# A change to a kernel

A Trainium2 kernel in raw Bass. Each change is traced through the code before it is run; then its result is given, and at the end why.

## The inputs

From the reference program:

~~~python
kernel_name = 'mk_gnn_preln_d1_gnn_r64_02fad3'
_drawn_inputs = setup_inputs
def setup_inputs(seed: int=0):
    np.random.seed(seed)
    _w = jnp.asarray
    def _rec_inputs():
        import jax
        import jax.numpy as jnp
        _gk = jax.random.key(seed)
        x = -0.000929 + 1 * jax.random.normal(jax.random.fold_in(_gk, 1), (100000, 32), jnp.float32)
        src = jax.random.randint(jax.random.fold_in(_gk, 2), (25000,), 0, 100000, jnp.int32)
        dst = jax.random.randint(jax.random.fold_in(_gk, 3), (25000,), 0, 100000, jnp.int32)
        _o = jnp.argsort(dst, stable=True)
        src = src[_o]
        dst = dst[_o]
        edge_attr_4 = 0.00086875 + 0.999764 * jax.random.normal(jax.random.fold_in(_gk, 11), (25000, 4), jnp.float32)
        edge_attr_8 = jax.random.uniform(jax.random.fold_in(_gk, 12), (25000, 8), jnp.float32, 0.0, 1)
        return (x, src, dst, edge_attr_4, edge_attr_8)
    x, src, dst, edge_attr_4, edge_attr_8 = _rec_inputs()
    def _L0_gnn_setup():
        import jax, jax.numpy as jnp
        import numpy as np
        N = 512
        E = 8192
        MUL = 8
        NB = 8
        HR = 64
        NTP = 4 * MUL * MUL
        AVG_NEI = 16.0
        INV_SQRT3 = 1.0 / np.sqrt(3.0)
        ALPHA = 1.0 / np.sqrt(2.0 * MUL)
        key = jax.random.key(seed)
        ks = jax.random.split(key, 12)
        h = jax.random.normal(ks[0], (N, 4 * MUL), jnp.float32)
        edge_index = jax.random.randint(ks[1], (2, E), 0, N)
        edge_sh = jax.random.normal(ks[2], (E, 4), jnp.float32)
        edge_radial = jax.random.uniform(ks[3], (E, NB), jnp.float32)
        def lin(k, fi, fo):
            return (jax.random.normal(k, (fi, fo), jnp.float32) / np.sqrt(fi)).astype(jnp.float32)
        W1 = lin(ks[4], NB, HR)
        b1 = jnp.zeros((HR,), jnp.float32)
        W2 = lin(ks[5], HR, HR)
        b2 = jnp.zeros((HR,), jnp.float32)
        W3 = lin(ks[6], HR, NTP)
        b3 = jnp.zeros((NTP,), jnp.float32)
        Ws = jax.random.normal(ks[7], (MUL, MUL), jnp.float32)
        Wv = jax.random.normal(ks[8], (MUL, MUL), jnp.float32)
        return dict(h=h, edge_index=edge_index, edge_sh=edge_sh, edge_radial=edge_radial, n_atoms=N, W1=W1, b1=b1, W2=W2, b2=b2, W3=W3, b3=b3, Ws=Ws, Wv=Wv)
    _L0_gnn_all = _L0_gnn_setup()
    _L0_gnn_in = {k: v for k, v in _L0_gnn_all.items() if k in ('W1', 'b1', 'W2', 'b2', 'W3', 'b3', 'Ws', 'Wv')}
    del _L0_gnn_all
    return {'x': x, 'src': src, 'dst': dst, 'edge_attr_4': edge_attr_4, 'edge_attr_8': edge_attr_8, 'L0_gnn_W1': _L0_gnn_in['W1'], 'L0_gnn_b1': _L0_gnn_in['b1'], 'L0_gnn_W2': _L0_gnn_in['W2'], 'L0_gnn_b2': _L0_gnn_in['b2'], 'L0_gnn_W3': _L0_gnn_in['W3'], 'L0_gnn_b3': _L0_gnn_in['b3'], 'L0_gnn_Ws': _L0_gnn_in['Ws'], 'L0_gnn_Wv': _L0_gnn_in['Wv']}
def setup_inputs(seed=0):
    import zlib
    import numpy as np
    out = dict(_drawn_inputs(seed))
    spreads = {'L0_gnn_b1': (0.0, 0.8), 'L0_gnn_b2': (0.0, 2.0), 'L0_gnn_b3': (0.0, 2.0)}
    factors = {'edge_attr_4': 3.787,
     'edge_attr_8': 8.0,
     'L0_gnn_W1': 4.731,
     'L0_gnn_W2': 4.337,
     'L0_gnn_W3': 3.972,
     'L0_gnn_Ws': 8.0,
     'L0_gnn_Wv': 6.018}
    for name, (base, spread) in spreads.items():
        noise = np.random.default_rng([zlib.crc32(name.encode()), seed]).standard_normal(out[name].shape)
        drawn = base * np.exp(spread * noise) if base else spread * noise
        out[name] = jnp.asarray(drawn.astype(out[name].dtype))
    for name, factor in factors.items():
        out[name] = (out[name] * factor).astype(out[name].dtype)
    return out
~~~

## The kernel

This version passes the check below. Parts that the changes do not touch are left out, as marked.

~~~python
import numpy as np
import concourse.bass as bass
from concourse import mybir
from contextlib import ExitStack
def gnn_layer(nc, x, src, dst, edge_sh, edge_radial, W1, b1, W2, b2, W3, b3, Ws, Wv, out):
    f32, bf16, i32 = mybir.dt.float32, mybir.dt.bfloat16, mybir.dt.int32
    ALU = mybir.AluOpType
    ACT = mybir.ActivationFunctionType
    X = mybir.AxisListType.X
    ds = bass.ds
    P = 128
    N, D = x.shape
    E = src.shape[0]
    MUL = Ws.shape[0]
    NB, HR = W1.shape
    NTP = W3.shape[1]
    EPS = 1e-5
    SCALE = float(1.0 / np.sqrt(2.0 * MUL) / np.sqrt(16.0))
    INV_SQRT3 = float(1.0 / np.sqrt(3.0))
    SELF = float(1.0 / np.sqrt(MUL))
    R = 16
    FULL = N // (P * R)
    CH = [(c * P * R, P, R) for c in range(FULL)]
# ... lines 24 to 28 left out
    NCH = len(CH)
    XS = 8
    DBODY = 8
    DLOOP = FULL // DBODY
    T = E // P
    TAIL = E - T * P
    UT, BT = 8, 4
    NU = T // UT
    NQ = 2 * NU + 1
    assert T + 1 == NU * UT + BT and TAIL > 0
    EARLY = NU // 2
    assert EARLY * 4 == FULL
    DR = D + 1
    BW = BT * P
    HL = (NU // 2 - 2) // 2
    NS = 4
# ... lines 45 to 50 left out
    with ctx:
        def sb(name, shape, dt=f32):
            return ctx.enter_context(nc.sbuf_tensor(name, shape, dt))
        def sem(name):
            return ctx.enter_context(nc.semaphore(name))
        ident = sb("ident", [P, P])
        center = sb("center", [P, P])
# ... lines 58 to 60 left out
        w1big = sb("w1big", [P, 4, P])
# ... lines 62 to 78 left out
        xin = sb("xin", [P, XS, R * D])
        oc = sb("oc", [P, XS, R * D])
        xTs = sb("xTs", [P, 2, R * D])
        rT = sb("rT", [P, 2, R * D])
        sqT = sb("sqT", [P, 2, R * D])
        nstd = sb("nstd", [P, 2, R])
        nrstd = sb("nrstd", [P, 2, R])
        src_slot = [sb(f"src_slot{i}", [P, UT], i32) for i in range(3)]
        xg = [sb(f"xg{i}", [P, UT * D]) for i in range(3)]
# ... lines 88 to 112 left out
        first = sb("first", [P, BT])
# ... lines 114 to 116 left out
        ps = ctx.enter_context(nc.psum_tensor("ps", [P, 8 * 512], f32))
        def bank(b, n=1):
            return ps[:, b * 512:(b + n) * 512]
        psXT = [bank(0), bank(1)]
        psXC = [bank(2), bank(3)]
        psY = [bank(4), bank(5)]
        psV = [bank(6)[:, 0:R], bank(7)[:, 0:R]]
        psTP = [bank(0, 2), bank(2, 2)]
        psMLP = bank(4)
        psER = bank(5)[:, 0:P]
        psDT = bank(6)
        psSUM = bank(7)[:, 0:BT * DR]
        names = """selfw_zero zeroed w_loaded selfw_loaded selfw_scaled selfw_placed pool_const dve_const b3_split b3_placed
            spare_stored landed dst_pad dst_loaded dst_cast sh_loaded
            xT_ready xT_copied xc_ready rs_done v_ready y_ready std_done rstd_done y_used o_done
            gsum_done gc_done gsq_done gvar_done gstd_done grstd_done h_done
            erT_ready erT_copied l1_ready x1_done l2_ready x2_done
            dot_done coef_done tp_ready prod_done red_done outer_done msg_done
# ... lines 135 to 137 left out
        x_loaded = [sem(f"x_loaded{i}") for i in range(XS)]
# ... lines 139 to 142 left out
        def rows(ap, c, base):
            _, p, r = CH[min(base, NCH - 1)]
            r0 = c * (P * R) if base < FULL else CH[base][0]
            return ap[ds(r0, p * r), :].rearrange("(p r) d -> p (r d)", p=p), p, r * D
        def unit_slot(odd):
            return 1 if odd else 2
        def unit_count(half, odd):
            return half + (EARLY // 2 + 1 if odd else 1)
        block = ctx.enter_context(nc.Block())
        @block.sync
        def _(sp):
            def load_src(u, slot):
                sp.dma_start(src_slot[slot][:, :], src_main[:, ds(u * UT, UT)]).then_inc(src_loaded[slot], 16)
            def load_er(u, slot):
                sp.dma_start(er[slot][:, 0:UT * NB], er_main[:, ds(u * UT * NB, UT * NB)])\
                  .then_inc(er_loaded[slot], 16)
            def load_x(c, base):
                if base >= XS:
                    sp.wait_ge(s["o_done"], c - XS + 1)
                v, p, n = rows(x_v, c, base)
                sp.dma_start(xin[0:p, base % XS, 0:n], v).then_inc(x_loaded[base % XS], 16)
            def store(c, base):
                sp.wait_ge(s["o_done"], c + 1)
                v, p, n = rows(out, c, base)
                sp.dma_start(v, oc[0:p, base % XS, 0:n]).then_inc(stored[base % XS], 16)
            lt = T - NU * UT
            for c in range(2):
# ... lines 170 to 175 left out
            for g in range(4):
                sp.dma_start(wself[g * D:(g + 1) * D, g * D:(g + 1) * D], wself32[:, :]).then_inc(s["selfw_placed"], 16)
            sp.wait_ge(s["zeroed"], 1)
            for k in range(UT):
                sp.wait_ge(s["xT_ready"], k + 1)
                if k < 4:
                    load_x(k + 4, k + 4)
                if k == 0:
                    for h in range(2):
                        sp.dma_start(b3f[:, h * NTP:(h + 1) * NTP], b3.rearrange("(a n) -> a n", a=1)).then_inc(s["w_loaded"], 16)
                        sp.dma_start(w3blk[h * HR:(h + 1) * HR, h * NTP:(h + 1) * NTP], W3).then_inc(s["w_loaded"], 16)
                if k == 1:
                    for h in range(2):
                        sp.dma_start(w2blk[h * HR:(h + 1) * HR, h * HR:(h + 1) * HR], W2).then_inc(s["w_loaded"], 16)
                        sp.dma_start(b1col[h * HR:(h + 1) * HR, :], b1.rearrange("(n a) -> n a", a=1)).then_inc(s["w_loaded"], 16)
                        sp.dma_start(b2col[h * HR:(h + 1) * HR, :], b2.rearrange("(n a) -> n a", a=1)).then_inc(s["w_loaded"], 16)
                if k == 2:
                    sp.dma_start(dst_i[:, 0:T], dst_main).then_inc(s["dst_loaded"], 16)
                    sp.dma_start(sh_all[:, 0:T * 4], sh_main).then_inc(s["sh_loaded"], 16)
                sp.dma_start(w1big[k * NB:(k + 1) * NB, k // 2, (k % 2) * HR:(k % 2 + 1) * HR], W1)\
                  .then_inc(s["w_loaded"], 16)
            load_src(EARLY + 1, 2)
            load_er(0, 0)
            load_er(1, 1)
            sp.dma_start(er[2][:, 0:lt * NB], er_main[:, NU * UT * NB:T * NB]).then_inc(s["erlast_loaded"], 16)
            sp.dma_start(er[2][0:TAIL, lt * NB:(lt + 1) * NB], edge_radial[T * P:E, :]).then_inc(s["erlast_loaded"], 16)
            sp.dma_start(sh_all[0:TAIL, T * 4:T * 4 + 4], edge_sh[T * P:E, :]).then_inc(s["sh_loaded"], 16)
            sp.wait_ge(s["dst_pad"], 1)
            sp.dma_start(dst_i[0:TAIL, T:T + 1], dst[T * P:E].rearrange("(n a) -> n a", a=1)).then_inc(s["dst_loaded"], 16)
            sp.dma_start(out[N:N + BT * P, :].rearrange("(p r) d -> p (r d)", p=P), spare0[:, :]).then_inc(s["spare_stored"], 16)
            def node_pass(i, first):
                for k in range(DBODY):
                    c = i * DBODY + k
# ... lines 209 to 231 left out
            def edge_pass(v, half, odd, tiles):
                for h in range(2):
                    sp.wait_ge(s["erT_ready"], 2 * v + h + 1)
                    load_er(2 * v + 2 + h, h)
                slot = unit_slot(odd)
                if tiles:
                    sp.wait_ge(gathered[slot], unit_count(half, odd) * 16 * UT)
                if tiles == UT:
                    load_src(EARLY + 3 + v, slot)
                elif tiles:
                    sp.dma_start(src_slot[slot][:, 0:lt], src_main[:, NU * UT:T]).then_inc(src_loaded[slot], 16)
                    sp.dma_start(src_slot[slot][0:TAIL, lt:lt + 1], src[T * P:E].rearrange("(n a) -> n a", a=1))\
                      .then_inc(src_loaded[slot], 16)
# ... lines 245 to 254 left out
        def _(pool):
# ... lines 256 to 259 left out
            def gather(t, slot):
                pool.indirect_dma_start(xg[slot][:, t * D:(t + 1) * D], None, x,
                                        bass.IndirectOffsetOnAxis(ap=src_slot[slot][:, t:t + 1], axis=0))\
                    .then_inc(gathered[slot], 16)
            def gather_early(i, first):
                for slot in range(2):
                    pool.wait_ge(src_loaded[slot], 16 * (i + 1))
                    if not first:
                        pool.wait_ge(s["gc_done"], 2 * i + slot - 1)
                        pool.nop(nofuse=True)
                    for t in range(UT):
                        gather(t, slot)
# ... lines 272 to 286 left out
            def scatter(q, k):
                pool.wait_ge(s["idx_done"], q + 1)
                if k != 0:
                    pool.wait_ge(s["scattered"], q * 16 * BT)
                pool.nop(nofuse=True).then_inc(s["landed"], 1)
                for a in range(BT):
                    pool.indirect_dma_start(out, bass.IndirectOffsetOnAxis(ap=idx_i[:, k % NS, a:a + 1], axis=0),
                                            sums[:, k % NS, a * DR:a * DR + D], None, compute_op=ALU.add)\
                        .then_inc(s["scattered"], 16)
            def edge_pass(v, half, odd, first, tiles):
                slot, nodd = unit_slot(1 - odd), 1 - odd
                if tiles:
                    pool.wait_ge(src_loaded[slot], 16 * unit_count(half + odd, nodd) + (16 if tiles < UT else 0))
                    pool.wait_ge(s["gc_done"], EARLY + v + 1)
                    pool.nop(nofuse=True)
                for k in range(4):
                    for t in (2 * k, 2 * k + 1):
                        if t < tiles:
                            gather(t, slot)
                    scatter(4 * v + k, k if first else k + 4)
            for k in range(XS):
                pool.wait_ge(stored[k], 16 * len(range(k, NCH, XS)))
            pool.wait_ge(s["spare_stored"], 16)
            edge_pass(0, 0, 0, True, UT)
# ... lines 311 to 318 left out
        def _(act):
            def copy_xT(c, base):
                _, p, r = CH[base]
                n = r // 4 * P if base >= FULL else R * D
                act.wait_ge(s["xT_ready"], c + 1)
                if base >= 2:
                    act.wait_ge(s["xc_ready"], c - 1)
                act.activation(xTs[:, base % 2, 0:n], psXT[base % 2][:, 0:n], ACT.Copy).then_inc(s["xT_copied"], 1)
            def relu_square(c, base):
                _, p, r = CH[base]
                n = r // 4 * P if base >= FULL else R * D
                act.wait_ge(s["xc_ready"], c + 1)
                if base >= 2:
                    act.wait_ge(s["y_ready"], c - 1)
                act.activation(sqT[:, base % 2, 0:n], psXC[base % 2][:, 0:n], ACT.Square)
                act.activation(rT[:, base % 2, 0:n], psXC[base % 2][:, 0:n], ACT.Relu).then_inc(s["rs_done"], 1)
            def node_std(c, base):
                _, p, r = CH[base]
                act.wait_ge(s["v_ready"], c + 1)
                if base >= 2:
                    act.wait_ge(s["rstd_done"], c - 1)
                act.activation(nstd[0:p, base % 2, 0:r], psV[base % 2][0:p, 0:r], ACT.Sqrt,
                               bias=epscol[0:p, :]).then_inc(s["std_done"], 1)
            def feat_square(n, w=UT * D):
                act.wait_ge(s["gc_done"], n + 1)
                act.activation(gsq[:, 0:w], gc[:, 0:w], ACT.Square).then_inc(s["gsq_done"], 1)
            def feat_std(n, w=UT):
                act.wait_ge(s["gvar_done"], n + 1)
                act.activation(gstd[:, 0:w], gvar[:, 0:w], ACT.Sqrt, bias=epscol[:, :], scale=1.0 / D)\
                   .then_inc(s["gstd_done"], 1)
# ... lines 349 to 351 left out
                with nc.allow_non_contiguous_dma(reason="64 weights"):
                    act.dma_start(wself32[MUL + i:D:3, MUL + i:D:3], Wv).then_inc(s["selfw_loaded"], 16)
            act.wait_ge(s["dve_const"], 1)
            def node_step(c, base, i, feats=True):
                if base < NCH:
                    copy_xT(c, base)
                if 1 <= base <= NCH:
                    relu_square(c - 1, base - 1)
                if 2 <= base <= NCH + 1:
                    node_std(c - 2, base - 2)
                if feats and base % 4 == 1:
                    feat_square(2 * i + base % 8 // 4)
                if feats and base % 4 == 3:
                    feat_std(2 * i + base % 8 // 4)
            for k in range(DBODY):
                node_step(k, k, 0)
                if k == 6:
                    act.wait_ge(s["b3_split"], 1)
                    act.dma_start(b3rows[1:2, :], b3mid[:, :]).then_inc(s["b3_placed"], 16)
                    act.dma_start(b3rows[2:3, :], b3lo[:, :]).then_inc(s["b3_placed"], 16)
# ... lines 372 to 376 left out
            def mlp_in(u, k):
                act.wait_ge(s["erT_ready"], u + 1)
                if k > 0:
                    act.wait_ge(s["l1_ready"], u)
                act.activation(erT[:, :], psER, ACT.Copy).then_inc(s["erT_copied"], 1)
            def mlp_one(u, k, w=4 * P):
                act.wait_ge(s["l1_ready"], u + 1)
                if k > 0:
                    act.wait_ge(s["l2_ready"], u)
                act.activation(x1[:, 0:w], psMLP[:, 0:w], ACT.Silu, bias=b1col[:, :]).then_inc(s["x1_done"], 1)
            def mlp_two(u, k, w=4 * P):
                act.wait_ge(s["l2_ready"], u + 1)
                if k > 1:
                    act.wait_ge(s["tp_ready"], 2 * u - 2)
                act.activation(x2[:, k % 2, 0:w], psMLP[:, 0:w], ACT.Silu, bias=b2col[:, :]).then_inc(s["x2_done"], 1)
            def copy_sums(q, k):
                act.wait_ge(s["sum_ready"], q + 1)
                if k >= NS:
                    act.wait_ge(s["landed"], q - NS + 2)
                act.activation(sums[:, k % NS, :], psSUM, ACT.Copy).then_inc(s["sums_done"], 1)
            def dst_col(q, k):
                if k >= NS:
                    act.wait_ge(s["sq_done"], q - NS + 1)
                act.activation(dcol[:, k % NS, :], dst_f[:, ds(q * BT, BT)], ACT.Copy).then_inc(s["dcol_done"], 1)
            def dst_square(q, k):
                act.wait_ge(s["dT_ready"], q + 1)
# ... lines 403 to 421 left out
                    m = act.activation(e[:, o], dsq[:, o], ACT.Relu, bias=onecol[:, :], scale=-1.0,
                                       accum_out=lcnt[:, k % NS, b:b + 1])
                m.then_inc(s["eq_done"], 1)
            act.wait_ge(s["dst_cast"], 1)
            dst_col(0, 0)
            dst_col(1, 1)
            act.wait_ge(s["w_loaded"], 16 * (2 + 8 + UT))
            mlp_in(0, 0)
            mlp_one(0, 0)
# ... lines 431 to 437 left out
            def edge_pass(v, first, last):
                n = EARLY + 1 + v
                for h in range(2):
                    u, k = 2 * v + h, (h if first else h + 4)
                    q, kq = 2 * u, 2 * k
                    end = last and h == 1
                    if h == 0 and not first:
                        feat_std(n - 1)
                    if not end:
                        mlp_in(u + 2, k + 2)
                    if not (first and h == 0):
                        copy_sums(q - 1, kq - 1)
                    dst_square(q + 1, kq + 1)
                    if not end:
                        mlp_one(u + 2, k + 2, 2 * P if last else 4 * P)
                        dst_col(q + 3, kq + 3)
                    dst_equal(q + 1, kq + 1)
                    if h == 1:
                        feat_square(n, BT * D if last else UT * D)
                    copy_sums(q, kq)
                    dst_square(q + 2, kq + 2)
                    if not end:
                        mlp_two(u + 2, k + 2, 2 * P if last else 4 * P)
                        dst_col(q + 4, kq + 4)
                    dst_equal(q + 2, kq + 2)
# ... lines 463 to 468 left out
            copy_sums(NQ - 1, NQ - 1)
        @block.tensor
        def _(pe):
            def transposes(c, base):
                _, p, r = CH[base]
                pe.wait_ge(x_loaded[base % XS], 16 * ((c - base % XS) // XS + 1) if isinstance(c, int)
                           else loaded_count(c, base))
                if base >= 2:
                    pe.wait_ge(s["xT_copied"], c - 1)
                for g in range(r // 4):
                    m = pe.transpose(psXT[base % 2][:, g * P:g * P + p], xin[0:p, base % XS, g * P:(g + 1) * P],
                                     ident[0:p, 0:p])
                m.then_inc(s["xT_ready"], 1)
            loaded = {}
            def loaded_count(c, base):
                return loaded["i"] * (16 * DBODY // XS) + 16 * ((base - DBODY) // XS + 1)
            def centre(c, base):
                _, p, r = CH[base]
                pe.wait_ge(s["xT_copied"], c + 1)
                if base >= 2:
                    pe.wait_ge(s["rs_done"], c - 1)
                n = r // 4 * P
                pe.matmul(psXC[base % 2][:, 0:n], center[:, :], xTs[:, base % 2, 0:n], start=True, stop=True)\
                  .then_inc(s["xc_ready"], 1)
            def products(c, base):
                _, p, r = CH[base]
                pe.wait_ge(s["rs_done"], c + 1)
                if base >= 2:
                    pe.wait_ge(s["std_done"], c - 1)
                    pe.wait_ge(s["y_used"], c - 1)
                for g in range(r // 4):
                    m = pe.matmul(psV[base % 2][0:p, 4 * g:4 * g + 4], sqT[:, base % 2, g * P:g * P + p], ones_g[:, :],
                                  start=True, stop=True)
                m.then_inc(s["v_ready"], 1)
                for g in range(r // 4):
                    m = pe.matmul(psY[base % 2][0:p, g * P:(g + 1) * P], rT[:, base % 2, g * P:g * P + p], wself[:, :],
                                  start=True, stop=True)
                m.then_inc(s["y_ready"], 1)
            def node_step(c, base):
                if base < NCH:
                    transposes(c, base)
                if 1 <= base <= NCH:
                    centre(c - 1, base - 1)
                if 2 <= base <= NCH + 1:
                    if base == 2:
                        pe.wait_ge(s["selfw_placed"], 64)
                    products(c - 2, base - 2)
            pe.wait_ge(s["pool_const"], 2)
            pe.wait_ge(s["dve_const"], 2)
            for k in range(DBODY):
                node_step(k, k)
            with pe.Fori(1, DLOOP) as i:
                loaded["i"] = i
                for k in range(DBODY):
                    node_step(i * DBODY + k, k + DBODY)
            for c in range(FULL, NCH + 2):
                node_step(c, c)
            def er_turn(u, k, slot, loads):
                if slot < 2:
                    pe.wait_ge(er_loaded[slot], 16 * loads)
                else:
                    pe.wait_ge(s["erlast_loaded"], 32)
                if k > 0:
                    pe.wait_ge(s["erT_copied"], u)
                pe.transpose(psER, er[slot][:, :], ident[:, :]).then_inc(s["erT_ready"], 1)
            def layer1(u, k, pairs=4):
                pe.wait_ge(s["erT_copied"], u + 1)
                if k > 0:
                    pe.wait_ge(s["x2_done"], u)
                for j in range(pairs):
                    m = pe.matmul(psMLP[:, j * P:(j + 1) * P], w1big[:, j, :], erT[:, :], start=True, stop=True)
                m.then_inc(s["l1_ready"], 1)
            def layer2(u, k, pairs=4):
                pe.wait_ge(s["x1_done"], u + 1)
                pe.matmul(psMLP[:, 0:pairs * P], w2blk[:, :], x1[:, 0:pairs * P], start=True, stop=True)\
                  .then_inc(s["l2_ready"], 1)
# ... lines 545 to 554 left out
            def dst_rows(q, k):
                pe.wait_ge(s["dcol_done"], q + 1)
                if k >= 1:
                    pe.wait_ge(s["sq_done"], q)
                for b in range(BT):
                    m = pe.transpose(psDT[:, b * P:(b + 1) * P], dcol[:, k % NS, b:b + 1].to_broadcast([P, P]), ident[:, :])
                m.then_inc(s["dT_ready"], 1)
# ... lines 562 to 583 left out
            def edge_pass(v, first, last):
                for h in range(2):
                    u, k = 2 * v + h, (h if first else h + 4)
                    q, kq = 2 * u, 2 * k
                    end = last and h == 1
                    layer3(q + 1, kq + 1, u)
                    dst_rows(q + 1, kq + 1)
                    if not end:
                        er_turn(u + 2, k + 2, 2 if last else h, v + 2)
                    if not (first and h == 0):
                        sum_batch(q - 1, kq - 1)
                    if not end:
                        layer1(u + 2, k + 2, 2 if last else 4)
                    layer3(q + 2, kq + 2, u + 1)
                    dst_rows(q + 2, kq + 2)
                    sum_batch(q, kq)
                    if not end:
                        layer2(u + 2, k + 2, 2 if last else 4)
# ... lines 602 to 608 left out
        def _(dve):
# ... lines 610 to 630 left out
            dve.wait_ge(s["pool_const"], 2)
            dve.tensor_tensor(center[:, :], center[:, :], ident[:, :], ALU.add).then_inc(s["dve_const"], 1)
            dve.wait_ge(s["selfw_loaded"], 64)
            dve.tensor_scalar(wself32[:, :], wself32[:, :], SELF, None, ALU.mult).then_inc(s["selfw_scaled"], 1)
            def scale_weights():
                dve.wait_ge(s["w_loaded"], 16 * (2 + 8 + UT))
                for w in (w3blk, b3f):
                    v = w[:, :].rearrange("p (h n) -> p h n", h=2)
                    dve.tensor_scalar(v[:, :, 0:MUL * MUL], v[:, :, 0:MUL * MUL], SCALE, None, ALU.mult)
                    dve.tensor_scalar(v[:, :, 2 * MUL * MUL:NTP], v[:, :, 2 * MUL * MUL:NTP], SCALE, None, ALU.mult)
                    m = dve.tensor_scalar(v[:, :, MUL * MUL:2 * MUL * MUL], v[:, :, MUL * MUL:2 * MUL * MUL],
                                          SCALE * INV_SQRT3, None, ALU.mult)
                    m.then_inc(s["b3_scaled"], 1)
                dve.wait_ge(s["b3_scaled"], 2)
                dve.tensor_copy(b3rows[0:1, :], b3f[:, :]).then_inc(s["b3_scaled"], 1)
                dve.wait_ge(s["b3_scaled"], 3)
                dve.tensor_tensor(b3f[:, :], b3f[:, :], b3rows[0:1, :], ALU.subtract).then_inc(s["b3_scaled"], 1)
                dve.wait_ge(s["b3_scaled"], 4)
                dve.tensor_copy(b3mid[:, :], b3f[:, :]).then_inc(s["b3_scaled"], 1)
                dve.wait_ge(s["b3_scaled"], 5)
                dve.tensor_tensor(b3r[:, :], b3f[:, :], b3mid[:, :], ALU.subtract).then_inc(s["b3_scaled"], 1)
                dve.wait_ge(s["b3_scaled"], 6)
                dve.tensor_copy(b3lo[:, :], b3r[:, :]).then_inc(s["b3_split"], 1)
            def node_out(c, base):
                _, p, r = CH[base]
                dve.wait_ge(s["std_done"], c + 1)
                dve.reciprocal(nrstd[0:p, base % 2, 0:r], nstd[0:p, base % 2, 0:r]).then_inc(s["rstd_done"], 1)
                dve.wait_ge(s["y_ready"], c + 1)
                dve.wait_ge(s["rstd_done"], c + 1)
                if base >= XS:
                    dve.wait_ge(stored[base % XS], store_count(c, base))
                o = oc[0:p, base % XS, 0:r * D].rearrange("p (r d) -> p r d", d=D)
                dve.tensor_tensor(o, psY[base % 2][0:p, 0:r * D].rearrange("p (r d) -> p r d", d=D),
                                  nrstd[0:p, base % 2, 0:r].rearrange("p (r a) -> p r a", a=1).to_broadcast([p, r, D]),
                                  ALU.mult).then_inc(s["y_used"], 1)
                dve.wait_ge(s["y_used"], c + 1)
                dve.tensor_tensor(oc[0:p, base % XS, 0:r * D], oc[0:p, base % XS, 0:r * D], xin[0:p, base % XS, 0:r * D],
                                  ALU.add).then_inc(s["o_done"], 1)
            loop = {}
            def store_count(c, base):
                if isinstance(c, int):
                    return 16 * (c // XS)
                return loop["i"] * (16 * DBODY // XS) + 16 * ((base - DBODY) // XS)
            def gathered_rows(slot, w):
                return xg[slot][:, 0:w * D].rearrange("p (t d) -> p t d", d=D)
            def feat_sum(n, slot, count, w=UT):
                dve.wait_ge(gathered[slot], count)
                dve.tensor_reduce(gsum[:, 0:w], gathered_rows(slot, w), X, ALU.add).then_inc(s["gsum_done"], 1)
            def feat_centre(n, slot, w=UT):
                dve.wait_ge(s["gsum_done"], n + 1)
                dve.scalar_tensor_tensor(out=gc[:, 0:w * D].rearrange("p (t d) -> p t d", d=D),
                                         in0=gsum[:, 0:w].rearrange("p (t a) -> p t a", a=1).to_broadcast([P, w, D]),
                                         scalar=-1.0 / D, in1=gathered_rows(slot, w), op0=ALU.mult, op1=ALU.add)\
                   .then_inc(s["gc_done"], 1)
            def feat_var(n, w=UT):
                dve.wait_ge(s["gsq_done"], n + 1)
                dve.tensor_reduce(gvar[:, 0:w], gsq[:, 0:w * D].rearrange("p (t d) -> p t d", d=D), X, ALU.add)\
                   .then_inc(s["gvar_done"], 1)
            def feat_rstd(n, w=UT):
                dve.wait_ge(s["gstd_done"], n + 1)
                dve.reciprocal(grstd[:, 0:w], gstd[:, 0:w]).then_inc(s["grstd_done"], 1)
            def feat_scale(n, w=UT):
                dve.wait_ge(s["grstd_done"], n + 1)
                dve.scalar_tensor_tensor(out=h_all[:, ds(n * (UT * D), w * D)].rearrange("p (t d) -> p t d", d=D),
                                         in0=gc[:, 0:w * D].rearrange("p (t d) -> p t d", d=D), scalar=0.0,
                                         in1=grstd[:, 0:w].rearrange("p (t a) -> p t a", a=1).to_broadcast([P, w, D]),
                                         op0=ALU.max, op1=ALU.mult).then_inc(s["h_done"], 1)
            def node_step(c, base, i, feats=True):
                if 2 <= base <= NCH + 1:
                    node_out(c - 2, base - 2)
                if feats:
                    n, slot = 2 * i + base % 8 // 4, base % 8 // 4
                    if base % 4 == 0:
                        feat_sum(n, slot, (i + 1) * (16 * UT))
                        feat_centre(n, slot)
                    if base % 4 == 2:
                        feat_var(n)
                    if base % 4 == 3:
                        feat_rstd(n)
                        feat_scale(n)
            for k in range(DBODY):
                node_step(k, k, 0)
                if k == 4:
                    scale_weights()
            dve.wait_ge(s["pool_const"], 4)
            dve.tensor_copy(trash[:, :], trash_i[:, :])
# ... lines 717 to 730 left out
                    node_step(i * DBODY + k, k + DBODY, i)
            for c in range(FULL, NCH + 2):
                node_step(c, c, DLOOP)
            def coefs(u, k, w=UT):
                t0 = u * UT
                hs = h_all[:, ds(t0 * D, w * D)].rearrange("p (t d) -> p t d", d=D)[:, :, 0:MUL]
                hv = h_all[:, ds(t0 * D, w * D)].rearrange("p (t d) -> p t d", d=D)[:, :, MUL:D]
                sh = sh_all[:, ds(t0 * 4, w * 4)].rearrange("p (t k) -> p t k", k=4)
                c = coef[:, k % 2, 0:w, :]
                dp = dotp[:, 0:w * 24].rearrange("p (t u i) -> p t u i", u=MUL, i=3)
                dve.tensor_tensor(dp, hv.rearrange("p t (u i) -> p t u i", i=3),
                                  sh[:, :, 1:4].rearrange("p t (a i) -> p t a i", a=1).to_broadcast([P, w, MUL, 3]),
                                  ALU.mult)
                m = dve.tensor_tensor(c[:, :, 0:MUL], hs, sh[:, :, 0:1].to_broadcast([P, w, MUL]), ALU.mult)
                m.then_inc(s["dot_done"], 1)
                dve.tensor_tensor(c[:, :, 3 * MUL:6 * MUL].rearrange("p t (i u) -> p t i u", i=3),
                                  hv.rearrange("p t (u i) -> p t i u", i=3),
                                  sh[:, :, 0:1].rearrange("p t (a i) -> p t a i", a=1).to_broadcast([P, w, 3, MUL]),
                                  ALU.mult)
                dve.tensor_copy(c[:, :, 2 * MUL:3 * MUL], hs)
                dve.wait_ge(s["dot_done"], u + 1)
                dve.tensor_reduce(c[:, :, MUL:2 * MUL], dp, X, ALU.add).then_inc(s["coef_done"], 1)
            def index_rank(q, k):
                dve.wait_ge(s["sums_done"], q + 1)
                rank = sums[:, k % NS, :].rearrange("p (t d) -> p t d", d=DR)[:, :, D]
                dve.scalar_tensor_tensor(out=first[:, :], in0=rank, scalar=rank_max[:, :], in1=dmt_all[:, ds(q * BT, BT)],
                                         op0=ALU.is_lt, op1=ALU.mult).then_inc(s["first_done"], 1)
            def index_later(q, k):
                dve.wait_ge(s["eq_done"], q + 1)
                dve.wait_ge(s["first_done"], q + 1)
                dve.scalar_tensor_tensor(out=idx_f[:, :], in0=lcnt[:, k % NS, :], scalar=0.5, in1=first[:, :],
                                         op0=ALU.is_lt, op1=ALU.mult).then_inc(s["idxf_done"], 1)
            def index_out(q, k):
                dve.wait_ge(s["idxf_done"], q + 1)
                dve.tensor_tensor(idx_i[:, k % NS, :], idx_f[:, :], trash[:, :], ALU.add).then_inc(s["idx_done"], 1)
            def products(q, k, u):
                r = k % 2
                w = psTP[k % 2].rearrange("p (t n) -> p t n", n=NTP)
                c = coef[:, k // 2 % 2, r * BT:(r + 1) * BT, :]
                dve.wait_ge(s["tp_ready"], q + 1)
                dve.wait_ge(s["coef_done"], u + 1)
                dve.tensor_tensor(prod[:, :, 0:192].rearrange("p t (g w) -> p t g w", w=MUL),
                                  w[:, :, 0:192].rearrange("p t (g w) -> p t g w", w=MUL),
                                  c[:, :, 0:24].rearrange("p t (g a) -> p t g a", a=1).to_broadcast([P, BT, 24, MUL]), ALU.mult)
                for i in range(3):
                    m = dve.tensor_tensor(prod[:, :, 192 + 64 * i:256 + 64 * i].rearrange("p t (g w) -> p t g w", w=MUL),
                                          w[:, :, 192:256].rearrange("p t (g w) -> p t g w", w=MUL),
                                          c[:, :, 24 + 8 * i:32 + 8 * i].rearrange("p t (g a) -> p t g a", a=1)
                                          .to_broadcast([P, BT, MUL, MUL]), ALU.mult)
                m.then_inc(s["prod_done"], 1)
            def sum_vectors(q, k):
                dve.wait_ge(s["prod_done"], q + 1)
                dve.tensor_reduce(red[:, :, :, :], prod[:, :, 128:384].rearrange("p t (g u w) -> p t g w u", u=MUL, w=MUL),
                                  X, ALU.add).then_inc(s["red_done"], 1)
            def sum_scalars(q, k):
                if k >= 2:
                    dve.wait_ge(s["sum_ready"], q - 1)
                dve.tensor_reduce(msg[:, k % 2, :, 0:MUL], prod[:, :, 0:128].rearrange("p t (u w) -> p t w u", w=MUL),
                                  X, ALU.add)
            def outer_product(q, k):
                dve.wait_ge(s["red_done"], q + 1)
                sh1 = sh_all[:, ds(q * (BT * 4), BT * 4)].rearrange("p (t k) -> p t k", k=4)[:, :, 1:4]
                dve.tensor_tensor(outer[:, :, :].rearrange("p t (w i) -> p t w i", i=3),
                                  red[:, :, 0, :].rearrange("p t (w a) -> p t w a", a=1).to_broadcast([P, BT, MUL, 3]),
                                  sh1.rearrange("p t (a i) -> p t a i", a=1).to_broadcast([P, BT, MUL, 3]), ALU.mult)\
                   .then_inc(s["outer_done"], 1)
            def vectors(q, k):
                dve.wait_ge(s["outer_done"], q + 1)
                dve.tensor_tensor(msg[:, k % 2, :, MUL:D].rearrange("p t (w i) -> p t w i", i=3),
                                  outer[:, :, :].rearrange("p t (w i) -> p t w i", i=3),
                                  red[:, :, 1:4, :].rearrange("p t i w -> p t w i"), ALU.add).then_inc(s["msg_done"], 1)
            dve.wait_ge(s["sh_loaded"], 32)
            def edge_pass(v, half, odd, first, last):
                n = EARLY + 1 + v
                fw = BT if last else UT
                slot = unit_slot(odd)
                count = unit_count(half, odd) * (16 * UT) - (16 * (UT - BT) if last else 0)
                for h in range(2):
                    u, ku = 2 * v + h, (h if first else h + 4)
                    dve.wait_ge(s["h_done"], n - 1 + h)
                    coefs(u, ku)
                    for r in range(2):
                        q, k = 2 * u + r, 2 * ku + r
                        ready = not (first and h == 0)
                        products(q, k, u)
                        if h == 1 and r == 0:
                            feat_sum(n, slot, count, fw)
                        if ready:
                            index_rank(q - 2, k - 2)
                        sum_vectors(q, k)
                        if h == 1 and r == 0:
                            feat_centre(n, slot, fw)
                        if ready:
                            index_later(q - 2, k - 2)
                        sum_scalars(q, k)
                        if ready:
                            index_out(q - 2, k - 2)
                        outer_product(q, k)
                        if not first and h == 0 and r == 1:
                            feat_rstd(n - 1)
                        if h == 1 and r == 1:
                            feat_var(n, fw)
                        vectors(q, k)
                        if not first and h == 0 and r == 1:
                            feat_scale(n - 1)
            edge_pass(0, 0, 0, True, False)
            with dve.Fori(0, HL) as i:
# ... lines 838 to 860 left out
_INS = ["x", "src", "dst", "edge_attr_4", "edge_attr_8", "L0_gnn_W1", "L0_gnn_b1", "L0_gnn_W2", "L0_gnn_b2",
        "L0_gnn_W3", "L0_gnn_b3", "L0_gnn_Ws", "L0_gnn_Wv"]
def kernel(**inputs):
# ... lines 864 to 869 left out
    for name in _INS:
        a = _np.ascontiguousarray(inputs[name])
        arrays[f"in_{name}_dram"] = a
        args.append(nc.dram_tensor(f"in_{name}_dram", a.shape, _mybir.dt.from_np(a.dtype), kind="ExternalInput").ap())
    n, d = inputs["x"].shape
    spare = 4 * 128
    args.append(nc.dram_tensor("out_dram", (n + spare, d), _mybir.dt.float32, kind="ExternalOutput").ap())
# ... lines 877 to 880 left out
~~~

## The check

Each version is built for the chip and then run in the instruction-level simulator with its race detector on. The run must end, and the outputs must be finite and agree with the reference within bounds. A version can fail by a data race, a semaphore race, a deadlock, NaN or inf, wrong values, a read of memory that it has not written, or a refusal by the build. The simulator fills memory that was never written with NaN and refuses most reads of bytes that still belong to an earlier tile.

## Change 1, to the kernel above

~~~diff
--- before.py
+++ after.py
@@ -81,6 +81,8 @@
         xTs = sb("xTs", [P, 2, R * D])
         rT = sb("rT", [P, 2, R * D])
         sqT = sb("sqT", [P, 2, R * D])
+        nsum = sb("nsum", [P, 2, R])
+        xc = sb("xc", [P, 2, R * D])
         nstd = sb("nstd", [P, 2, R])
         nrstd = sb("nrstd", [P, 2, R])
         src_slot = [sb(f"src_slot{i}", [P, UT], i32) for i in range(3)]
@@ -120,7 +122,7 @@
         psXT = [bank(0), bank(1)]
         psXC = [bank(2), bank(3)]
         psY = [bank(4), bank(5)]
-        psV = [bank(6)[:, 0:R], bank(7)[:, 0:R]]
+        psV = [bank(6)[:, 0:R], bank(6)[:, R:2 * R]]
         psTP = [bank(0, 2), bank(2, 2)]
         psMLP = bank(4)
         psER = bank(5)[:, 0:P]
@@ -128,7 +130,7 @@
         psSUM = bank(7)[:, 0:BT * DR]
         names = """selfw_zero zeroed w_loaded selfw_loaded selfw_scaled selfw_placed pool_const dve_const b3_split b3_placed
             spare_stored landed dst_pad dst_loaded dst_cast sh_loaded
-            xT_ready xT_copied xc_ready rs_done v_ready y_ready std_done rstd_done y_used o_done
+            xsum_done xc_done xT_ready xT_copied xc_ready rs_done v_ready y_ready std_done rstd_done y_used o_done
             gsum_done gc_done gsq_done gvar_done gstd_done grstd_done h_done
             erT_ready erT_copied l1_ready x1_done l2_ready x2_done
             dot_done coef_done tp_ready prod_done red_done outer_done msg_done
@@ -321,17 +323,24 @@
                 _, p, r = CH[base]
                 n = r // 4 * P if base >= FULL else R * D
                 act.wait_ge(s["xT_ready"], c + 1)
-                if base >= 2:
-                    act.wait_ge(s["xc_ready"], c - 1)
-                act.activation(xTs[:, base % 2, 0:n], psXT[base % 2][:, 0:n], ACT.Copy).then_inc(s["xT_copied"], 1)
+                if base >= 4:
+                    act.wait_ge(s["xc_ready"], c - 3)
+                act.activation(xTs[:, base // 2 % 2, 0:n], psXT[0][:, 0:n], ACT.Copy).then_inc(s["xT_copied"], 2)
             def relu_square(c, base):
                 _, p, r = CH[base]
                 n = r // 4 * P if base >= FULL else R * D
-                act.wait_ge(s["xc_ready"], c + 1)
+                if base % 2 == 0:
+                    act.wait_ge(s["xc_ready"], c + 1)
+                    src_bank = psXC[base // 2 % 2]
+                else:
+                    act.wait_ge(s["xT_ready"], c + 1)
+                    src_bank = psXT[1]
                 if base >= 2:
                     act.wait_ge(s["y_ready"], c - 1)
-                act.activation(sqT[:, base % 2, 0:n], psXC[base % 2][:, 0:n], ACT.Square)
-                act.activation(rT[:, base % 2, 0:n], psXC[base % 2][:, 0:n], ACT.Relu).then_inc(s["rs_done"], 1)
+                q = src_bank[:, 0:n] if p == P else src_bank[:, 0:p]
+                m = n if p == P else p
+                act.activation(sqT[:, base % 2, 0:m], q, ACT.Square)
+                act.activation(rT[:, base % 2, 0:m], q, ACT.Relu).then_inc(s["rs_done"], 1)
             def node_std(c, base):
                 _, p, r = CH[base]
                 act.wait_ge(s["v_ready"], c + 1)
@@ -352,17 +361,17 @@
                 with nc.allow_non_contiguous_dma(reason="64 weights"):
                     act.dma_start(wself32[MUL + i:D:3, MUL + i:D:3], Wv).then_inc(s["selfw_loaded"], 16)
             act.wait_ge(s["dve_const"], 1)
-            def node_step(c, base, i, feats=True):
-                if base < NCH:
+            def node_step(c, base, i):
+                if base < NCH and base % 2 == 0:
                     copy_xT(c, base)
                 if 1 <= base <= NCH:
                     relu_square(c - 1, base - 1)
                 if 2 <= base <= NCH + 1:
                     node_std(c - 2, base - 2)
-                if feats and base % 4 == 1:
-                    feat_square(2 * i + base % 8 // 4)
-                if feats and base % 4 == 3:
-                    feat_std(2 * i + base % 8 // 4)
+                if base >= 4 and base % 4 == 0:
+                    feat_square(2 * i + base % 8 // 4 - 1)
+                if base >= 4 and base % 4 == 1:
+                    feat_std(2 * i + base % 8 // 4 - 1)
             for k in range(DBODY):
                 node_step(k, k, 0)
                 if k == 6:
@@ -422,6 +431,7 @@
                     m = act.activation(e[:, o], dsq[:, o], ACT.Relu, bias=onecol[:, :], scale=-1.0,
                                        accum_out=lcnt[:, k % NS, b:b + 1])
                 m.then_inc(s["eq_done"], 1)
+            feat_square(EARLY)
             act.wait_ge(s["dst_cast"], 1)
             dst_col(0, 0)
             dst_col(1, 1)
@@ -441,7 +451,7 @@
                     u, k = 2 * v + h, (h if first else h + 4)
                     q, kq = 2 * u, 2 * k
                     end = last and h == 1
-                    if h == 0 and not first:
+                    if h == 0:
                         feat_std(n - 1)
                     if not end:
                         mlp_in(u + 2, k + 2)
@@ -469,32 +479,41 @@
             copy_sums(NQ - 1, NQ - 1)
         @block.tensor
         def _(pe):
+            loop = {}
             def transposes(c, base):
                 _, p, r = CH[base]
-                pe.wait_ge(x_loaded[base % XS], 16 * ((c - base % XS) // XS + 1) if isinstance(c, int)
-                           else loaded_count(c, base))
-                if base >= 2:
-                    pe.wait_ge(s["xT_copied"], c - 1)
+                if base % 2 == 0:
+                    pe.wait_ge(x_loaded[base % XS], loaded_count(c, base))
+                    rows_in = xin[0:p, base % XS, :]
+                    if base >= 2:
+                        pe.wait_ge(s["xT_copied"], c - 1)
+                else:
+                    pe.wait_ge(s["xc_done"], c + 1)
+                    rows_in = xc[0:p, base // 2 % 2, :]
+                    if base >= 2:
+                        pe.wait_ge(s["rs_done"], c - 1)
                 for g in range(r // 4):
-                    m = pe.transpose(psXT[base % 2][:, g * P:g * P + p], xin[0:p, base % XS, g * P:(g + 1) * P],
+                    m = pe.transpose(psXT[base % 2][:, g * P:g * P + p], rows_in[:, g * P:(g + 1) * P],
                                      ident[0:p, 0:p])
                 m.then_inc(s["xT_ready"], 1)
-            loaded = {}
             def loaded_count(c, base):
-                return loaded["i"] * (16 * DBODY // XS) + 16 * ((base - DBODY) // XS + 1)
+                if isinstance(c, int):
+                    return 16 * (c // XS + 1)
+                return loop["i"] * (16 * DBODY // XS) + 16 * ((base - DBODY) // XS + 1)
             def centre(c, base):
                 _, p, r = CH[base]
                 pe.wait_ge(s["xT_copied"], c + 1)
-                if base >= 2:
-                    pe.wait_ge(s["rs_done"], c - 1)
+                if base >= 4:
+                    pe.wait_ge(s["rs_done"], c - 3)
                 n = r // 4 * P
-                pe.matmul(psXC[base % 2][:, 0:n], center[:, :], xTs[:, base % 2, 0:n], start=True, stop=True)\
-                  .then_inc(s["xc_ready"], 1)
+                pe.matmul(psXC[base // 2 % 2][:, 0:n], center[:, :], xTs[:, base // 2 % 2, 0:n], start=True, stop=True)\
+                  .then_inc(s["xc_ready"], 2)
             def products(c, base):
                 _, p, r = CH[base]
                 pe.wait_ge(s["rs_done"], c + 1)
+                if base >= 1:
+                    pe.wait_ge(s["std_done"], c)
                 if base >= 2:
-                    pe.wait_ge(s["std_done"], c - 1)
                     pe.wait_ge(s["y_used"], c - 1)
                 for g in range(r // 4):
                     m = pe.matmul(psV[base % 2][0:p, 4 * g:4 * g + 4], sqT[:, base % 2, g * P:g * P + p], ones_g[:, :],
@@ -507,7 +526,7 @@
             def node_step(c, base):
                 if base < NCH:
                     transposes(c, base)
-                if 1 <= base <= NCH:
+                if 1 <= base <= NCH and base % 2 == 1:
                     centre(c - 1, base - 1)
                 if 2 <= base <= NCH + 1:
                     if base == 2:
@@ -518,7 +537,7 @@
             for k in range(DBODY):
                 node_step(k, k)
             with pe.Fori(1, DLOOP) as i:
-                loaded["i"] = i
+                loop["i"] = i
                 for k in range(DBODY):
                     node_step(i * DBODY + k, k + DBODY)
             for c in range(FULL, NCH + 2):
@@ -651,6 +670,22 @@
                 dve.tensor_tensor(b3r[:, :], b3f[:, :], b3mid[:, :], ALU.subtract).then_inc(s["b3_scaled"], 1)
                 dve.wait_ge(s["b3_scaled"], 6)
                 dve.tensor_copy(b3lo[:, :], b3r[:, :]).then_inc(s["b3_split"], 1)
+            def centre_rows(c, base):
+                _, p, r = CH[base]
+                dve.wait_ge(x_loaded[base % XS], loaded_count(c, base))
+                xr = xin[0:p, base % XS, 0:r * D].rearrange("p (r d) -> p r d", d=D)
+                k = base // 2 % 2
+                dve.tensor_reduce(nsum[0:p, k, 0:r], xr, X, ALU.add).then_inc(s["xsum_done"], 2)
+                if base >= 4:
+                    dve.wait_ge(s["xT_ready"], c - 3)
+                dve.wait_ge(s["xsum_done"], c + 1)
+                dve.scalar_tensor_tensor(out=xc[0:p, k, 0:r * D].rearrange("p (r d) -> p r d", d=D),
+                                         in0=nsum[0:p, k, 0:r].rearrange("p (r a) -> p r a", a=1).to_broadcast([p, r, D]),
+                                         scalar=-1.0 / D, in1=xr, op0=ALU.mult, op1=ALU.add).then_inc(s["xc_done"], 2)
+            def loaded_count(c, base):
+                if isinstance(c, int):
+                    return 16 * (c // XS + 1)
+                return loop["i"] * (16 * DBODY // XS) + 16 * ((base - DBODY) // XS + 1)
             def node_out(c, base):
                 _, p, r = CH[base]
                 dve.wait_ge(s["std_done"], c + 1)
@@ -695,19 +730,20 @@
                                          in0=gc[:, 0:w * D].rearrange("p (t d) -> p t d", d=D), scalar=0.0,
                                          in1=grstd[:, 0:w].rearrange("p (t a) -> p t a", a=1).to_broadcast([P, w, D]),
                                          op0=ALU.max, op1=ALU.mult).then_inc(s["h_done"], 1)
-            def node_step(c, base, i, feats=True):
+            def node_step(c, base, i):
+                if base % 2 == 0 and base + 1 < NCH:
+                    centre_rows(c + 1, base + 1)
                 if 2 <= base <= NCH + 1:
                     node_out(c - 2, base - 2)
-                if feats:
-                    n, slot = 2 * i + base % 8 // 4, base % 8 // 4
-                    if base % 4 == 0:
-                        feat_sum(n, slot, (i + 1) * (16 * UT))
-                        feat_centre(n, slot)
-                    if base % 4 == 2:
-                        feat_var(n)
-                    if base % 4 == 3:
-                        feat_rstd(n)
-                        feat_scale(n)
+                n, slot = 2 * i + base % 8 // 4, base % 8 // 4
+                if base >= 4 and base % 4 == 1:
+                    feat_var(n - 1)
+                if base >= 4 and base % 4 == 3:
+                    feat_rstd(n - 1)
+                    feat_scale(n - 1)
+                if base % 4 == 3:
+                    feat_sum(n, slot, (i + 1) * (16 * UT))
+                    feat_centre(n, slot)
             for k in range(DBODY):
                 node_step(k, k, 0)
                 if k == 4:
@@ -731,6 +767,7 @@
                     node_step(i * DBODY + k, k + DBODY, i)
             for c in range(FULL, NCH + 2):
                 node_step(c, c, DLOOP)
+            feat_var(EARLY)
             def coefs(u, k, w=UT):
                 t0 = u * UT
                 hs = h_all[:, ds(t0 * D, w * D)].rearrange("p (t d) -> p t d", d=D)[:, :, 0:MUL]
@@ -826,12 +863,12 @@
                         if ready:
                             index_out(q - 2, k - 2)
                         outer_product(q, k)
-                        if not first and h == 0 and r == 1:
+                        if h == 0 and r == 1:
                             feat_rstd(n - 1)
                         if h == 1 and r == 1:
                             feat_var(n, fw)
                         vectors(q, k)
-                        if not first and h == 0 and r == 1:
+                        if h == 0 and r == 1:
                             feat_scale(n - 1)
             edge_pass(0, 0, 0, True, False)
             with dve.Fori(0, HL) as i:
~~~

### Trace

1. Hunks in order.
 - SBUF: adds `nsum` [P,2,16] and `xc` [P,2,512], 4224 bytes per partition.
 - PSUM: `psV[1]` moves from bank 7 to bank 6, columns 16 to 31.
 - Semaphores: `xsum_done` and `xc_done` are new.
 - ACT: `copy_xT` runs for even chunks only, from `psXT[0]`, adding 2 to `xT_copied`. `relu_square` reads `psXC` for even chunks and `psXT[1]` for odd ones. `feat_square` and `feat_std` run later, with `feat_square(EARLY)` after the node part and `feat_std` in the first edge pass.
 - PE: odd chunks transpose `xc` rows. `centre` runs for even chunks with +2. `products` waits `std_done >= c`.
 - DVE: `centre_rows` is new, and the feature calls move by some steps. `feat_var(EARLY)` follows the node part, and the first edge pass gains `feat_rstd` and `feat_scale`.
 - SP and Pool: no hunk.

2. Sizes. N=100000 gives FULL=48, DLOOP=6, and 1696 rows over. E=25000 gives T=195, TAIL=40, NU=24, EARLY=12. The old tail reached unit 12's `feat_rstd` at base 51, so `range(FULL, NCH + 2)` must reach 51 and NCH is 50. The CH tail lines are left out; 128x12 plus 40x4 rows fits 1696.

3. Does `src_bank[:, 0:p]` lose columns in a tail chunk? With p=40 and r=4 there is one group. The transpose writes columns 0 to 39 of `psXT[1]`, and `products` reads `sqT[:, ..., 0:40]`. The narrower read matches under that reading of CH.

4. Even-chunk counts. `xT_copied` after chunk c (even) is c+2, and `centre` waits c+1, so it needs that copy. `transposes(c)` even waits c-1, while copy(c-2) left c, so `psXT[0]` is free. `copy_xT` at base 4 waits `xc_ready` >= 1, which centre(0) makes 2; `xTs` slot 0 is free. `centre(4)` waits `rs_done` >= 1, which frees `psXC[0]`.

5. Is an increment of 2 on a compute instruction legal? The Trainium skill's overview says compute semaphores go by 1, while stating no refusal of 2. This stays a small risk.

6. Odd-chunk counts. `xc_done` is raised by 2 per odd chunk: chunk 1 gives 2, chunk 3 gives 4, chunk 5 gives 6, chunk 7 gives 8. `transposes` odd waits `xc_done >= c+1`, so chunk 7 needs 8, which only `centre_rows(7, 7)` provides. The `xc` slot for chunk 5 was chunk 1's; `xT_ready >= 2` covers the transpose of chunk 1. `nsum` is written by the reduce and read after `xsum_done >= c+1`.

7. Bank 6 now holds both `psV` halves. Can PE write one while ACT reads the other? `products(c)` waits `std_done >= c`, so node_std(c-1) has completed. In the edge part `psDT` is bank 6; `dst_rows(0)` waits `dcol_done >= 1`, and `dst_col(0, 0)` sits after every `node_std` on ACT's FIFO queue. No collision found there.

8. Feature shift. DVE base 3 does sum and centre of unit 0, ACT base 4 squares it, DVE base 5 does `feat_var(0)`, ACT base 5 does `feat_std(0)`, and DVE base 7 does rstd and scale of 0, then sum of unit 1. In the Fori, k=1 gives n-1=2i-1, consistent. In the tail, base 51 scales unit 11 and centres unit 12; `feat_square(12)`, `feat_var(12)` and `feat_std(12)` follow, and `feat_scale(12)` comes at h=0, r=1. The h=0 `coefs` waits `h_done` >= 12 and the h=1 one waits 13. Both can be met.

9. What else stands in DVE's prologue between those steps? The unchanged lines are `node_step(k, k, 0)` then `if k == 4: scale_weights()`. DVE's order is therefore:
 - k=0: `centre_rows(1)`
 - k=2: `centre_rows(3)`, node_out(0)
 - k=3: node_out(1), feat_sum(0)
 - k=4: `centre_rows(5)`, node_out(2), then `scale_weights()`
 - k=6: `centre_rows(7)`
 So `scale_weights` runs with `xc_done` at 6.

10. What does `scale_weights` need? Its first line waits `w_loaded` >= 16 * (2 + 8 + UT) = 288, that is 18 DMAs. On SP, k=0 issues four (two each of `b3f` and `w3blk`), k=1 issues six (`w2blk`, `b1col`, `b2col` twice), and each k from 0 to 7 issues one `w1big` load. The sum is 4+6+8 = 18, so all are required, the `w1big` load of k=7 included.

11. When does SP issue that last load? Its loop begins `sp.wait_ge(s["xT_ready"], k + 1)`, so k=7 needs `xT_ready` >= 8. PE adds 1 per `transposes`, so the eighth is chunk 7's. In the old code that transpose waited only for `x_loaded[7]` and `xT_copied >= 6`, both reachable with DVE stopped after step 4: products(4) in front of it needed `y_used >= 3`, given by node_out(2).

12. In the new code `transposes(7, 7)` waits `xc_done >= 8`. By step 6 that comes from `centre_rows(7, 7)`, issued at DVE k=6, behind `scale_weights`. The chain closes: DVE waits for `w_loaded` 288, SP waits for `xT_ready` 8, PE waits for `xc_done` 8, and DVE would supply it only after its wait. With seven `w1big` loads `w_loaded` can be at most 272.

13. Could an unprinted line break the cycle? An extra `w_loaded` increment in SP's left-out lines 170 to 175 would make the total exceed the awaited 288, while ACT's own wait before the MLP uses the same 16 * (2 + 8 + UT). The printed 18 match the constant exactly. The diff moves neither SP's pacing nor the `k == 4` call.

14. ACT also stops: `feat_std(0)` at base 5 waits `gvar_done >= 1`, and `feat_var(0)` is DVE's step 5, behind the same wait. This is a consequence, and it even stops PE earlier: products(4) has rs_done 5 from relu_square(4) in ACT's step 5, which precedes `feat_std`, so PE gets as far as the start of step 7. The stop at chunk 7 remains.

15. Weighing. The cycle of step 12 depends on no timing and is met in the first eight chunks, before any output is compared. The increment of 2 is only a weak build risk. The forecast is a hang: DVE in `scale_weights`, SP at `xT_ready` 8, PE at `xc_done` 8.

Verdict before the run: it deadlocks (chance of passing: 3 in 100).

### Result

The version deadlocked.

~~~text
DeadlockException: Deadlock detected!
simulate(): machine quiescent with 18 timeline(s) still parked — deadlock:
  core 0 I-1276: parked on SemWait { wait: SyncWait { sync_type: semaphore, id: 131, ant_name: Some("gvar_done"), wait_mode: sem_ge_imm, wait_value: Some(1), wait_reg: None }, receive_overhead_ns: 8 }
  core 0 I-1937: parked on SemWait { wait: SyncWait { sync_type: semaphore, id: 117, ant_name: Some("xc_done"), wait_mode: sem_ge_imm, wait_value: Some(8), wait_reg: None }, receive_overhead_ns: 12 }
  core 0 I-2697: parked on SemWait { wait: SyncWait { sync_type: semaphore, id: 102, ant_name: Some("w_loaded"), wait_mode: sem_ge_imm, wait_value: Some(288), wait_reg: None }, receive_overhead_ns: 7 }
[cut]
~~~

## Trying a fix

Steps 10 to 12 found it: the parked waits are `w_loaded` 288 in `scale_weights` and `xc_done` 8 in `transposes(7, 7)`. The message is cut before SP's line. `centre_rows(7, 7)` must precede `scale_weights`, which must still precede ACT's step 7, held by `b3_split`.

~~~diff
--- before.py
+++ after.py
@@ -747,5 +747,5 @@
             for k in range(DBODY):
                 node_step(k, k, 0)
-                if k == 4:
+                if k == 6:
                     scale_weights()
             dve.wait_ge(s["pool_const"], 4)
~~~

At DVE k=6 `centre_rows(7, 7)` has raised `xc_done` to 8, and `rs_done` 6 comes from ACT's step 6, ahead of its `b3_split` wait. PE, SP and `w_loaded` 288 can follow. At k=7, `node_out(5)` would need ACT's step 7, behind `b3_split`, so only k=6 fits. The remaining risks are later ones that the hang hid: the shifted features, the tail read under a left-out CH, and races on the reused slots. The counts printed look consistent. Chance of passing: 82 in 100.

The patched version passed the check.

The pass confirms that moving `scale_weights()` to `k == 6` frees the ring and shows no second fault in the simulator; the patched version was not run on a chip. It cures the fault and keeps the change whole, with the scaling two steps later in DVE's order. "must precede" and "only k=6 fits" hold only with the other lines unmoved: SP could also issue the last `w1big` loads at an earlier `xT_ready`.

## Why change 1 failed

The rule is in the code: each engine takes its queue in order, so a wait also holds back every later increment on that queue, and a ring of such waits never opens. In the starting kernel the same SP and DVE lines were safe, because chunk 7 was transposed straight from `xin` and needed nothing from DVE past its step 4. A chip would hang too; the Trainium skill's page on hangs names unsatisfiable semaphore waits as a cause.

The trace in hindsight. The forecast before the run was right, and steps 9 to 12 decided it; step 14 also named the stop of ACT correctly as a consequence.

Step 14 is false in "it even stops PE earlier": `relu_square(4)` and `node_std(3)` precede `feat_std(0)` in ACT's step 5, so `products(4)` can run and PE stops at chunk 7, as that step itself then says.

Step 5's doubt is settled for the build and simulator: the patched version keeps the increments of 2. Steps 2 and 3 leaned on left-out CH tail lines, and step 2 inferred the old tail's range; the verdict needed neither. Step 13 inferred unprinted SP lines from the matching constant.

To carry over. When a change makes one engine's step depend on a new producer on another engine, list every blocking wait already in the producer's queue ahead of it. Follow each back to whatever raises it, DMA issue loops paced by the consumer's own semaphore included.
